# A change to a kernel

A Trainium2 kernel in raw Bass. Each change is traced through the code before it is run; then its result is given, and at the end why.

## The inputs

From the reference program:

~~~python
kernel_name = 'mk_conv_attn_hybrid_d2_conv_nchw256_r4_d4c63b'
~~~

The reference program's inputs, by name, type and shape:

~~~text
x: float32 [4, 64, 16, 16]
L0_conv_proj1_w: float32 [64, 64]
L0_conv_proj1_b: float32 [64]
L0_conv_conv0_w: float32 [64, 1, 5, 5]
L0_conv_conv0_b: float32 [64]
L0_conv_inproj_w: float32 [64, 64]
L0_conv_inproj_b: float32 [64]
L0_conv_dw_w: float32 [64, 1, 3, 3]
L0_conv_dw_b: float32 [64]
L0_conv_ln_g: float32 [64]
L0_conv_ln_b: float32 [64]
L0_conv_off_w: float32 [64, 144]
L0_conv_off_b: float32 [144]
L0_conv_mask_w: float32 [64, 72]
L0_conv_mask_b: float32 [72]
L0_conv_outproj_w: float32 [64, 64]
L0_conv_outproj_b: float32 [64]
L0_conv_conv_w: float32 [64, 64]
L0_conv_conv_b: float32 [64]
L0_conv_proj2_w: float32 [64, 64]
L0_conv_proj2_b: float32 [64]
L1_attn_att_w: float32 [192]
L1_attn_z_w: float32 [64, 128]
L1_attn_z_b: float32 [64]
L1_attn_r_w: float32 [64, 128]
L1_attn_r_b: float32 [64]
L1_attn_f_w: float32 [64, 128]
L1_attn_f_b: float32 [64]
L1_ffn_router_w: float32 [8, 64]
L1_ffn_w1: float32 [8, 64, 64]
L1_ffn_b1: float32 [8, 64]
L1_ffn_w2: float32 [8, 64, 64]
L1_ffn_b2: float32 [8, 64]
~~~

## The kernel

This version passes the check below. Parts that the changes do not touch are left out, as marked.

~~~python
from contextlib import ExitStack
import concourse.bass as bass
from concourse import mybir
ALU = mybir.AluOpType
ACT = mybir.ActivationFunctionType
AX_X = mybir.AxisListType.X
F32 = mybir.dt.float32
BF16 = mybir.dt.bfloat16
I32 = mybir.dt.int32
P = 128
B, C, H, W = 4, 64, 16, 16
BL = 2
BH = B // BL
# ... lines 14 to 16 left out
G, GC, K3 = 8, 8, 3
NPT = K3 * K3
XL = 4
XQ = W // XL
XG = XL * G
VW = XL * C
OM = 3 * G * NPT
E = 8
EP = E // 2
K5 = 5
UP, HP = W + 4, W + 2
VP = W + 4
VWX = XL + 4
# ... lines 30 to 33 left out
AR = 3
POOLED = (3, 4)
WARM = {"projection": 8, "conv5": 2, "weights": 8, "close_l0": 2, "route": 4}
QB = 4
PARTS = 3
# ... lines 39 to 56 left out
def conv_attn_moe(nc, A_x, A_w, v_dram, out):
    ctx = ExitStack()
    with ctx:
        def sb(name, shape, dt=F32):
            return ctx.enter_context(nc.sbuf_tensor(name, shape, dt))
        def sem(name):
            return ctx.enter_context(nc.semaphore(name))
        wts = sb("wts", [P, NCOL])
        def w(name, a=0, b=None, p0=0, p1=P):
            at, width = COL[name]
            return wts[p0:p1, at + a:at + (width if b is None else b)]
        def half(bh):
            return bh * 64, bh * 64 + 64
        x_in = sb("x_in", [P, BL, HW])
        ones = sb("ones", [PARTS, P], BF16)
# ... lines 72 to 79 left out
        pick_b = sb("pick_b", [PARTS * E, EP * P], BF16)
        ident_b = sb("ident_b", [P, P], BF16)
        b_row = sb("b_row", [PARTS, C + OM], BF16)
        b_row_rest = sb("b_row_rest", [PARTS, 2, C + OM])
        b_row_part = sb("b_row_part", [PARTS, 2, C + OM], BF16)
        b2_parts = sb("b2_parts", [PARTS * E, PARTS, C], BF16)
        b2_rest = sb("b2_rest", [PARTS * E, 2, C])
# ... lines 87 to 89 left out
        h_dense = sb("h_dense", [P, BL, HW])
        b_dwc = sb("b_dwc", [P, 1])
        ln_room = sb("ln_room", [P, 4 * BL, HW])
        sq, lnv, rstd, xn = (ln_room[:, i * BL:(i + 1) * BL, :] for i in range(4))
# ... lines 94 to 100 stand in the diff
        psum_p = sb("psum_p", [P, BL, XG])
        rsum = sb("rsum", [P, BL, XG])
        hat = sb("hat", [P, BL, K3, 2, NPT * XG])
        o_abs = sb("o_abs", [P, BL, 2 * NPT * XG])
        a5_rows_sb = o_abs[:, :, 0:len(POOLED) * K5 * XG].rearrange("p b (y c) -> p b y c", y=len(POOLED))
        over_sum = sb("over_sum", [P, BL])
        far = sb("far", [1, BL], I32)
        ym = sb("ym", [P, BL, K3, NPT * XG])
        terms = sb("terms", [P, BL, K3, K3, NPT * XG])
        diag_room = terms[:, :, :, :, :].rearrange("p b x y c -> p (b x y c)")
        diag5 = diag_room[:, 0:PE5 * TILE].rearrange("p (k n) -> p k n", k=PE5)
        diag3 = diag_room[:, PE5 * TILE:(PE5 + PE3) * TILE].rearrange("p (k n) -> p k n", k=PE3)
        prod = sb("prod", [P, BL, K5, K5, VW])
# ... lines 114 to 116 left out
        samp = sb("samp", [P, BL, VW])
# ... lines 118 to 121 left out
        s_pos = sb("s_pos", [P, BL, 2, NPT * XG])
        s_hy = sb("s_hy", [P, NPT * XG])
        s_hx = sb("s_hx", [P, NPT * XG])
        s_min = sb("s_min", [P, NPT * XG])
        s_v = sb("s_v", [P, W * C])
        zeros = s_v[:, 0:B * VP * VP * C // P]
        s_term = sb("s_term", [P, VW])
        s_out = sb("s_out", [P, VW])
        slow_mark = sb("slow_mark", [1, BL])
        taken = {"prod": 0, "terms": 0}
# ... lines 132 to 175 left out
        NT = IT * BH
# ... lines 177 to 180 left out
        p1 = sb("p1", [P, BL, NT, E])
# ... lines 182 to 197 left out
        ps = ctx.enter_context(nc.psum_tensor("ps", [P, BL * QB, 512], F32))
        def bank(bl, i):
            return ps[:, bl * QB + i, :]
# ... lines 201 to 234 left out
        sq1_done = sem("sq1_done")
        var1_done = sem("var1_done")
        ln1_done = sem("ln1_done")
        rstd1_done = sem("rstd1_done")
# ... lines 239 to 248 stand in the diff
        psum_done = sem("psum_done")
        a5_copied = sem("a5_copied")
        pool_prod_done = sem("pool_prod_done")
        slabs_done = sem("slabs_done")
# ... lines 253 to 255 left out
        ym_done = sem("ym_done")
        terms_done = sem("terms_done")
        over_done = sem("over_done")
# ... lines 259 to 317 left out
        gelu_done = sem("gelu_done")
        spread_done = sem("spread_done")
        hcmb_done = sem("hcmb_done")
        y_done = sem("y_done")
# ... lines 322 to 328 stand in the diff
        slow_loaded = [sem(f"slow_loaded{bl}") for bl in range(BL)]
        def grid(ap):
            return ap.rearrange("p (y x) -> p y x", y=H)
        def tokens(tile, bl, bh, xl):
            p0, p1_ = half(bh)
            return tile[p0:p1_, bl, xl:HW:XL]
        def row_group(r):
            return r * TILE, r * TILE + TILE
        def tap5_out(r, t):
            o0, o1 = row_group(t)
            return ps[o0:o1, r, :].rearrange("p (b y x) -> p b y x", b=BL, y=H)
        def tap3_out(bl, r, t):
            o0, o1 = row_group(t)
            return grid(ps[o0:o1, QB * (1 - bl) + r, 0:HW])
        def tap5_banks(bl, first, last):
            return ps[:, first:last, bl * HW:(bl + 1) * HW]
        def tap3_banks(bl, first, last):
            at = QB * (1 - bl)
            return ps[:, at + first:at + last, 0:HW]
        def h_ps(bl):
            return ps[:, (QB, 0)[bl], (HW, 0)[bl]:(HW, 0)[bl] + HW]
# ... lines 350 to 356 left out
        def hid_in(bl, ep):
            at = ep % 2 * HW
            return ps[:, bl * QB:bl * QB + BH, at:at + HW]
        def expert(n):
            return n // 4 * 2 + n % 2, n // 2 % BL
        def spread_bank(n):
            return bank(n % 2, 2) if n // 2 != 2 else bank(0, n % 2)
        def slab_bank(bl, r):
            return ps[:, ((2, 3, 6, 7), (0, 1, 5, 7))[bl][r], 0:VW]
# ... lines 366 to 377 stand in the diff
            i, at = (0, first) if first < AR else (1, first - AR)
            return bank(bl, i)[:, at * K5 * XG:(at + last - first) * K5 * XG].rearrange(
                "p (y x c) -> p y x c", x=K5, c=XG)
        block = ctx.enter_context(nc.Block())
        @block.sync
        def _(sp):
            sp.dma_start(x_in[:, :, :], A_x).then_inc(x_loaded, 16)
            for i in (1, 3):
                sp.dma_start(wts[:, CUTS[i]:CUTS[i + 1]], A_w[:, CUTS[i]:CUTS[i + 1]]).then_inc(w_loaded[i], 16)
            sp.wait_ge(zeros_set, 1)
            sp.dma_start(v_dram.rearrange("b y x c -> (b y x c)").rearrange("(p n) -> p n", p=P),
                         zeros[:, :]).then_inc(v_cleared, 16)
            sp.wait_ge(v_cleared, 16)
            for bl in range(BL):
                sp.wait_ge(v_copied, bl + 1)
                for bh in range(BH):
                    p0, p1_ = half(bh)
                    inside = v_dram[BL * bh + bl, 2:2 + H, 2:2 + W, :].rearrange("y (q x) c -> y q (x c)", q=XQ)
# ... lines 396 to 407 stand in the diff
            sp.wait_ge(out_stored, 16 * BL)
        @block.gpsimd
        def _(pool):
            g = nc.gpsimd
            g.memset(upad[:, :, :, :], 0.0).then_inc(pads_zero, 1)
            g.memset(ones[:, :], 1.0).then_inc(ones_set, 1)
# ... lines 414 to 419 left out
            g.tensor_tensor(diag3[:, :, :], ident4[:, :].unsqueeze(1).broadcast_to([P, PE3, TILE]),
                            w("w3", 0, PE3).unsqueeze(2).broadcast_to([P, PE3, TILE]), ALU.mult).then_inc(diag3_set, 1)
            pool.wait_ge(center4_cleared, 1)
            blocks = center4[:, :, :].rearrange("p i c -> p (i c)")
            own = bass.AP(blocks.tensor, blocks.offset, [list(blocks.ap[0]), [C + TILE, 2], [1, TILE]])
            g.tensor_scalar(own, ident4[:, :].unsqueeze(1).broadcast_to([P, 2, TILE]), -1.0 / C, None,
# ... lines 426 to 431 stand in the diff
            left = w("b_row", p1=PARTS)
            for i in range(PARTS - 1):
                if i:
# ... lines 435 to 437 left out
                g.tensor_scalar(b_row_rest[:, i, :], b_row_part[:, i, :], w("later", i, i + 1, 0, PARTS), None,
                                ALU.mult).then_inc(b_row_step, 1)
                pool.wait_ge(b_row_step, 3 * i + 2)
                g.tensor_tensor(b_row_rest[:, i, :], b_row_rest[:, i, :], left, ALU.add).then_inc(b_row_step, 1)
                left = b_row_rest[:, i, :]
            pool.wait_ge(b_row_step, 3 * PARTS - 3)
            g.tensor_copy(b_row[:, :], left).then_inc(b_row_step, 1)
            pool.wait_ge(w_loaded[4], 16)
            g.tensor_copy(pick_b[:, :], w("pick", p1=PARTS * E)).then_inc(pick_set, 1)
            g.tensor_copy(ident_b[:, :], w("ident")).then_inc(pick_set, 1)
            left = w("b2", p1=PARTS * E)
            for i in range(PARTS):
                if i:
                    pool.wait_ge(b2_step, 2 * i)
                g.tensor_copy(b2_parts[:, i, :], left).then_inc(b2_step, 1)
                if i < PARTS - 1:
                    pool.wait_ge(b2_step, 2 * i + 1)
# ... lines 455 to 461 stand in the diff
                weights = a5_rows_sb[:, bl, dy - AR, :].rearrange("p (d x) -> p d x", d=K5)
# ... lines 463 to 469 stand in the diff
            for bl in range(BL):
                pool.wait_ge(far_set, bl + 1)
                is_far = pool.value_load(far[0:1, bl:bl + 1], min_val=0, max_val=1)
# ... lines 473 to 480 stand in the diff
                    g.tensor_tensor(points(pos), points(pos), base, ALU.add)
                    pool.drain()
                    g0 = COL["grid"][0]
                    def hats(dst, axis, coordinate):
                        at = wts[:, bass.ds(g0 + coordinate, 1)].broadcast_to([P, NPT * XG])
                        g.tensor_tensor(dst, s_pos[:, bl, axis, :], at, ALU.subtract)
                        pool.drain()
                        g.tensor_scalar(s_min[:, :], dst, 0.0, None, ALU.min)
                        pool.drain()
                        g.tensor_scalar(dst, dst, 0.0, None, ALU.max)
                        pool.drain()
                        g.tensor_tensor(dst, s_min[:, :], dst, ALU.subtract)
                        pool.drain()
                        g.tensor_scalar(dst, dst, 1.0, 0.0, ALU.add, ALU.max)
                        pool.drain()
                    with pool.Fori(0, H) as y:
                        for bh in range(BH):
                            p0, p1_ = half(bh)
                            row = v_dram[BL * bh + bl].rearrange("y x c -> y (x c)")[bass.ds(y + 2, 1),
                                                                                      2 * C:(2 + W) * C]
                            pool.dma_start(s_v[p0:p1_, :], row.broadcast_to([64, W * C])).then_inc(slow_loaded[bl], 16)
                        hats(s_hy[:, :], 1, y)
                        pool.wait_ge(slow_loaded[bl], 16 * BH * (y + 1))
                        g.tensor_tensor(s_hy[:, :], s_hy[:, :], prob[:, bl, :], ALU.mult)
                        pool.drain()
                        with pool.Fori(0, W) as x:
                            hats(s_hx[:, :], 0, x)
                            g.tensor_tensor(s_hx[:, :], s_hx[:, :], s_hy[:, :], ALU.mult)
                            pool.drain()
                            for a, b, n in ((0, 4, 4), (0, 2, 2), (0, 1, 1), (0, 8, 1)):
                                into = s_hx[:, a * XG:(a + n) * XG]
                                g.tensor_tensor(into, into, s_hx[:, b * XG:(b + n) * XG], ALU.add)
# ... lines 513 to 527 left out
            for bl in range(BL):
                pool.wait_ge(x2_done, bl + 1)
                pool.wait_ge(t2_done, bl + 1)
                g.tensor_tensor(base_out[:, bl, :], t2[:, bl, :], x2[:, bl, :], ALU.add).then_inc(base_done, 1)
        @block.scalar
        def _(act):
# ... lines 534 to 541 left out
            for bl in range(BL):
                act.wait_ge(proj1_done, bl + 1)
                a.activation(upad[:, bl, 2:2 + H, 2:2 + W], grid(bank(bl, 0)[:, 0:HW]), ACT.Gelu,
                             bias=w("b_proj1")).then_inc(u_ready, 1)
            a.preload_act_table_set(LN_EXP)
            act.wait_ge(taps5_done, 1)
            for bl in range(BL):
                a.activation(by_tap5[:, bl, 0:TG // 2, :], tap5_banks(bl, 0, TG // 2), ACT.Copy).then_inc(out5_act, 1)
            act.wait_ge(combos_done, 1)
            act.wait_ge(w_loaded[1], 16)
            a.activation(w_oc[:, :], bank(1, 2)[:, HW:HW + P], ACT.Copy)
            a.activation(b_oc[:, :], bank(1, 2)[:, HW + P:HW + P + 1], ACT.Identity, bias=w("b_conv"))
            a.activation(b_dwc[:, :], bank(1, 2)[:, HW + P + 1:HW + P + 2], ACT.Copy)
            a.activation(router_c[:, :], bank(1, 3)[:, HW + P:HW + P + BH * E], ACT.Copy)
            a.activation(w2c[:, :], bank(1, 3)[:, HW:HW + P], ACT.Copy).then_inc(combos_copied, 1)
            for bl in range(BL):
                act.wait_ge(h_ready, bl + 1)
                a.activation(grid(h_dense[:, bl, :]), hpad[:, bl, 1:1 + H, 1:1 + W], ACT.Copy).then_inc(h_copied, 1)
            for bl in range(BL):
                act.wait_ge(taps3_done, bl + 1)
                a.activation(by_tap3[:, bl, 0:TG // 2, :], tap3_banks(bl, 0, TG // 2), ACT.Copy).then_inc(out3_act, 1)
            def square(bl, src, dst, ready, done, bias=0.0):
                act.wait_ge(ready, bl + 1)
                a.activation(dst[:, bl, :], src, ACT.Square, bias=bias).then_inc(done, 1)
            def inverse_std(bl, log, dst, ready, between, done, src=None):
                act.wait_ge(ready, bl + 1)
                a.activation(log[:, bl, :], bank(bl, 1)[:, 0:HW] if src is None else src, ACT.Ln,
                             bias=w("eps")).then_inc(between, 1)
                act.wait_ge(between, bl + 1)
                a.activation(dst[:, bl, :], log[:, bl, :], ACT.Exp, scale=-0.5).then_inc(done, 1)
# ... lines 572 to 575 left out
            a.preload_act_table(ACT.Gelu)
            for bl in range(BL):
                act.wait_ge(xn_done, bl + 1)
                a.activation(x1[:, bl, :], xn[:, bl, :], ACT.Gelu, bias=w("b_ln"),
# ... lines 580 to 610 stand in the diff
                a.activation(a5_rows_sb[:, bl, :, :].rearrange("p y c -> p (y c)"),
                             bank(bl, 1)[:, 0:len(POOLED) * K5 * XG], ACT.Copy).then_inc(a5_copied, 1)
            def copy_slabs(bl, half_):
                act.wait_ge(slabs_done, bl + 1)
                a.activation(by_slab[:, bl, 2 * half_:2 * half_ + 2, :], slab_pair(bl, half_),
                             ACT.Copy).then_inc(slabs_act, 1)
            def samples(bl):
                act.wait_ge(sT_done, bl + 1)
                a.activation(samp_t[:, bl, :].rearrange("p (q x) -> p x q", x=XL),
                             bank(bl, 3)[:, 0:HW].rearrange("p (x q) -> p x q", x=XL), ACT.Copy).then_inc(sT_copied, 1)
            def copy_tokens(bl):
                act.wait_ge(xtok_done, bl + 1)
                both_it = bank(bl, 2).rearrange("p (t c) -> p t c", t=IT)
                a.activation(a_col[:, bl, :, :], both_it[:, :, P:P + BH], ACT.Copy).then_inc(acol_copied, 1)
                a.activation(xh_tok[:, bl, :, :], both_it[:, :, 0:P], ACT.Copy).then_inc(xtok_copied, 1)
            def softmax_exp(bl):
                act.wait_ge(nbias_done, bl + 1)
                for bh in range(BH):
                    for it in range(IT):
                        a.activation(pr[:, bl, bh * IT + it, :], bank(bl, bh)[:, it * HW:(it + 1) * HW], ACT.Exp,
                                     bias=nbias[:, bl, it, bh:bh + 1],
                                     accum_out=prsum[:, bl, it, bh:bh + 1]).then_inc(exp_done, 1)
            def copy_turned(bl):
                act.wait_ge(pT_done, 2 * bl + 1)
                a.activation(prT[:, bl, 0, :], bank(bl, 0), ACT.Copy).then_inc(pT_copied_act, 1)
            def copy_att(bl):
                act.wait_ge(att_done, bl + 1)
                a.activation(att[:, bl, :], bank(bl, 2)[:, HW:2 * HW], ACT.Copy).then_inc(att_copied, 1)
            def gates(bl):
                act.wait_ge(gates_done, 2 * bl + 1)
                a.activation(rt[:, bl, :], bank(bl, 3)[:, HW:2 * HW], ACT.Tanh, bias=half_rf[:, 0:1],
                             scale=0.5).then_inc(r_done, 1)
                a.activation(zt[:, bl, :], bank(bl, 3)[:, 0:HW], ACT.Tanh, bias=w("b_z")).then_inc(z_done, 1)
# ... lines 644 to 651 stand in the diff
            copy_slabs(0, 0)
            copy_slabs(1, 0)
            samples(0)
            samples(1)
# ... lines 656 to 677 left out
            for bl in range(BL):
                act.wait_ge(gap_done, bl + 1)
                a.activation(lead[:, bl, :], gap[:, bl, :], ACT.Tanh, scale=-0.5).then_inc(lead_done, 1)
            for n in range(EP * BL):
                ep, bl = expert(n)
                act.wait_ge(hid_done, n // 2 + 1)
                a.activation(h_act[:, bl, ep, :].rearrange("p (b n) -> p b n", b=BH), hid_in(bl, ep), ACT.Gelu,
                             bias=w("b1", ep, ep + 1)).then_inc(gelu_done, 1)
        @block.vector
        def _(dve):
# ... lines 688 to 690 left out
            v.tensor_tensor(ident4[:, :], w("ident2", 0, TILE), w("ident2", TILE, C), ALU.add).then_inc(ident4_set, 1)
            dve.wait_ge(ident4_set, 1)
            v.tensor_tensor(diag5[:, :, :], ident4[:, :].unsqueeze(1).broadcast_to([P, PE5, TILE]),
                            w("w5", 0, PE5).unsqueeze(2).broadcast_to([P, PE5, TILE]), ALU.mult).then_inc(diag5_set, 1)
            def taps(bl, first, side, acc, padded, weights, bias, step):
                for n, k in enumerate(range(first, side * side)):
                    src = padded[:, bl, k // side:k // side + H, k % side:k % side + W]
                    if n == 0:
                        v.tensor_scalar(grid(acc[:, bl, :]), src, w(weights, k, k + 1), w(bias), ALU.mult,
                                        ALU.add).then_inc(step, 1)
                    else:
                        dve.wait_ge(step, bl * (side * side - first) + n)
                        v.scalar_tensor_tensor(out=grid(acc[:, bl, :]), in0=src, scalar=w(weights, k, k + 1),
                                               in1=grid(acc[:, bl, :]), op0=ALU.mult, op1=ALU.add).then_inc(step, 1)
            def add_taps(bl):
                dve.wait_ge(conv5_done, bl + 1)
                dve.wait_ge(acc5_step, (bl + 1) * (K5 * K5 - PE5))
                v.tensor_tensor(hpad[:, bl, 1:1 + H, 1:1 + W], grid(h_ps(bl)), grid(acc5[:, bl, :]),
                                ALU.add).then_inc(h_ready, 1)
            for bl in range(BL):
                dve.wait_ge(u_ready, bl + 1)
                taps(bl, PE5, K5, acc5, upad, "w5", "b_conv0", acc5_step)
# ... lines 713 to 721 left out
            def normed1(bl):
                dve.wait_ge(rstd1_done, bl + 1)
                dve.wait_ge(combos_copied, 1)
                v.scalar_tensor_tensor(out=xn[:, bl, :], in0=d1_ps(bl), scalar=b_dwc[:, 0:1], in1=rstd[:, bl, :],
                                       op0=ALU.add, op1=ALU.mult).then_inc(xn_done, 1)
            normed1(0)
            normed1(1)
            for bl in range(BL):
# ... lines 730 to 760 stand in the diff
            def inverse_sums(bl):
                dve.wait_ge(psum_done, bl + 1)
                v.reciprocal(rsum[:, bl, :], psum_p[:, bl, :]).then_inc(rsum_done, 1)
            def copy_slabs(bl, half_):
                dve.wait_ge(slabs_done, bl + 1)
# ... lines 766 to 772 stand in the diff
                v.tensor_tensor(prod[:, bl, dy, :, :].rearrange("p d (x c) -> p d x c", c=GC), win,
                                a5_rows(bl, dy, dy + 1)[:, 0].unsqueeze(3).broadcast_to([P, K5, XG, GC]),
                                ALU.mult).then_inc(prod_done, 1)
            def flags(bl):
                dve.wait_ge(over_total, bl + 1)
                v.tensor_scalar(far[:, bl:bl + 1], bank(bl, 2)[0:1, 0:1], 0.0, None, ALU.is_gt).then_inc(far_set, 1)
            def normalise(bl):
                dve.wait_ge(sum_done, bl + 1)
                dve.wait_ge(rsum_done, bl + 1)
                v.tensor_tensor(samp[:, bl, :].rearrange("p (x c) -> p x c", c=GC),
                                bank(bl, 2)[:, 0:VW].rearrange("p (x c) -> p x c", c=GC),
                                rsum[:, bl, :].unsqueeze(2).broadcast_to([P, XG, GC]), ALU.mult).then_inc(samp_done, 1)
            def gate_u(bl):
# ... lines 786 to 788 left out
                v.scalar_tensor_tensor(out=grid(zu[:, bl, :]), in0=grid(bank(bl, 2)[:, 0:HW]), scalar=b_oc[:, 0:1],
                                       in1=upad[:, bl, 2:2 + H, 2:2 + W], op0=ALU.add,
                                       op1=ALU.mult).then_inc(zu_done, 1)
            def copy_t0(bl):
                dve.wait_ge(t0_done, bl + 1)
                dve.wait_ge(xb_ready, 1)
                v.tensor_tensor(t0[:, bl, :], bank(bl, 2)[:, 0:HW], xb[:, bl, :], ALU.add).then_inc(t0_copied, 1)
            def normed2(bl):
                dve.wait_ge(rstd2_done, bl + 1)
                v.tensor_tensor(xh[:, bl, :], bank(bl, 3)[:, 0:HW], rstd2[:, bl, :], ALU.mult).then_inc(xh_done, 1)
                dve.wait_ge(xh_done, bl + 1)
                v.tensor_scalar(q[:, bl, :], xh[:, bl, :], w("wc"), w("wb"), ALU.mult, ALU.add).then_inc(q_done, 1)
            def score_max(bl):
# ... lines 802 to 807 left out
                v.tensor_tensor(a_max[:, bl, :, :], smax[:, bl, :, :], a_col[:, bl, :, :],
                                ALU.add).then_inc(amax_done, 1)
                dve.wait_ge(amax_done, bl + 1)
                v.tensor_tensor(nbias[:, bl, :, :], a_col[:, bl, :, :], a_max[:, bl, :, :],
                                ALU.subtract).then_inc(nbias_done, 1)
            def t0_xh(bl):
                dve.wait_ge(t0_copied, bl + 1)
                dve.wait_ge(xh_done, bl + 1)
                v.scalar_tensor_tensor(out=t0h[:, bl, :], in0=xh[:, bl, :], scalar=0.5, in1=t0[:, bl, :], op0=ALU.mult,
                                       op1=ALU.add).then_inc(t0h_done, 1)
            def inverse_rows(bl):
                for bh in range(BH):
# ... lines 820 to 822 left out
                    for it in range(IT):
                        v.tensor_scalar(norm[:, bl, bh * IT + it, :], w("ident"), prinv[:, bl, it, bh:bh + 1], None,
                                        ALU.mult).then_inc(norm_done, 1)
# ... lines 826 to 828 left out
            def gated(bl):
                dve.wait_ge(r_done, bl + 1)
                v.scalar_tensor_tensor(out=rx_[:, bl, :], in0=rt[:, bl, :], scalar=0.5, in1=xh[:, bl, :], op0=ALU.mult,
                                       op1=ALU.mult).then_inc(rx_done, 1)
                dve.wait_ge(rx_done, bl + 1)
                dve.wait_ge(t0h_done, bl + 1)
                v.tensor_tensor(gsum[:, bl, :], rx_[:, bl, :], t0h[:, bl, :], ALU.add).then_inc(gsum_done, 1)
                dve.wait_ge(z_done, bl + 1)
                dve.wait_ge(f_done, bl + 1)
                v.scalar_tensor_tensor(out=fz_[:, bl, :], in0=ft[:, bl, :], scalar=1.0, in1=zt[:, bl, :], op0=ALU.add,
                                       op1=ALU.mult).then_inc(fz_done, 1)
                dve.wait_ge(fz_done, bl + 1)
                dve.wait_ge(gsum_done, bl + 1)
                v.scalar_tensor_tensor(out=t2[:, bl, :], in0=fz_[:, bl, :], scalar=0.5, in1=gsum[:, bl, :],
                                       op0=ALU.mult, op1=ALU.add).then_inc(t2_done, 1)
# ... lines 844 to 859 stand in the diff
            inverse_sums(1)
            copy_slabs(1, 1)
            normalise(0)
            normalise(1)
# ... lines 864 to 886 left out
            def over_e(t, bl):
                return t[:, bl, :].unsqueeze(2).broadcast_to([P, NT, E])
# ... lines 889 to 895 left out
            for bl in range(BL):
                dve.wait_ge(route_step[bl], 1)
                v.tensor_tensor(rsub[:, bl, :, :], logits(bl), over_e(rmax, bl), ALU.subtract).then_inc(rsub_done, 1)
# ... lines 899 to 911 left out
            for bl in range(BL):
                normed3(bl)
                dve.wait_ge(rstd_turned, bl + 1)
                v.tensor_tensor(gap[:, bl, :], m2[:, bl, :], rstd_tok(bl), ALU.mult).then_inc(gap_done, 1)
# ... lines 916 to 923 left out
            for bl in range(BL):
                dve.wait_ge(route_step[bl], steps[0])
                v.tensor_tensor(cparts[:, bl, :, 2, :], crest[:, bl, :, :], cparts[:, bl, :, 1, :],
                                ALU.subtract).then_inc(comb_done, 1)
            for bl in range(BL):
                dve.wait_ge(combT_done, bl + 1)
                v.tensor_copy(comb_t[:, bl, :],
                              bank(bl, 2).bitcast(BF16)[0:PARTS * E, 0:BH * HW]).then_inc(combT_copied, 1)
            for n in range(EP * BL):
# ... lines 933 to 937 left out
                v.tensor_tensor(h_cmb[:, bl, ep % 2, :], h_act[:, bl, ep, :], spread_bank(n),
                                ALU.mult).then_inc(hcmb_done, 1)
            for bl in range(BL):
                dve.wait_ge(base_done, bl + 1)
                dve.wait_ge(y_done, 2 * EP - 2 + 2 * bl)
                v.tensor_tensor(res[:, bl, :], bank(bl, 3)[:, 0:HW], base_out[:, bl, :], ALU.add).then_inc(res_done, 1)
        @block.tensor
        def _(pe):
            def mm(out_, lhsT, rhs, start=True, stop=True):
                return nc.tensor.matmul(out_, lhsT, rhs, start=start, stop=stop, skip_group_check=True)
# ... lines 948 to 957 left out
            def conv5():
                for step in range(PE5 // TG):
                    for r in range(TG):
                        p0, p1_ = row_group(r)
# ... lines 962 to 974 left out
            def conv3(bl):
                pe.wait_ge(h_ready, bl + 1)
                for first in range(0, PE3, TG):
                    for r in range(TG):
                        p0, p1_ = row_group(r)
# ... lines 980 to 984 left out
            def sum_taps3(bl):
# ... lines 986 to 988 left out
                for part in range(2):
                    for bh in range(BH):
                        o0, o1 = half(bh)
# ... lines 992 to 1006 left out
            def values(bl):
                pe.wait_ge(h_copied, bl + 1)
                mm(bank(bl, 0)[:, 0:VW].rearrange("p (x c) -> p x c", c=C), ones[:, :],
                   b_row[:, 0:C].unsqueeze(1).broadcast_to([PARTS, XL, C]), True, False)
                for xl in range(XL):
                    for bh in range(BH):
                        p0, p1_ = half(bh)
                        last = mm(bank(bl, 0)[p0:p1_, xl * C:(xl + 1) * C], tokens(h_dense, bl, bh, xl),
# ... lines 1015 to 1030 stand in the diff
            conv5()
            combos()
            sum_taps5(0)
            sum_taps5(1)
# ... lines 1035 to 1037 left out
            conv3(1)
            sum_taps3(0)
            sum_taps3(1)
            pe.wait_ge(w_loaded[2], 16)
            pe.wait_ge(ones_set, 1)
            pe.wait_ge(b_row_step, 3 * PARTS - 2)
            variance1(0)
            offset_bias(0)
            variance1(1)
            values(0)
            values(1)
            offsets(0)
            offset_bias(1)
            offsets(1)
# ... lines 1052 to 1073 stand in the diff
                if dy in POOLED:
                    pe.wait_ge(pool_prod_done, len(POOLED) * bl + POOLED.index(dy) + 1)
                else:
                    pe.wait_ge(prod_done, (K5 - len(POOLED)) * bl + dy + 1)
                for dx in range(K5):
                    n = at * K5 + dx
                    o0, o1 = row_group(n % TG)
                    for r in groups:
                        p0, p1_ = row_group(r)
                        last = mm(slab_bank(bl, r)[o0:o1, :], ident4[p0:p1_, :], prod[p0:p1_, bl, dy, dx, :],
                                  n < TG, n >= K5 * K5 - TG)
                if at == K5 - 1:
                    last.then_inc(slabs_done, 1)
            def window_sum(bl):
# ... lines 1088 to 1090 left out
                if bl:
                    pe.wait_ge(a5_copied, BL)
                    pe.wait_ge(prod_done, K5 - len(POOLED))
# ... lines 1094 to 1099 left out
                for at in range(first, K5):
# ... lines 1101 to 1109 left out
            def to_channels(bl):
                pe.wait_ge(samp_done, bl + 1)
                pe.wait_ge(slow_done, bl + 1)
                for xl in range(XL):
                    for bh in range(BH):
                        p0, p1_ = half(bh)
# ... lines 1116 to 1127 left out
            def variance(bl, tile, ready, done):
                pe.wait_ge(ready, bl + 1)
                mm(bank(bl, 1)[:, 0:HW], w("mean"), tile[:, bl, :]).then_inc(done, 1)
            def scores(bl, it):
# ... lines 1132 to 1134 left out
                for m in range(2):
                    for bh in range(BH):
                        p0, p1_ = half(bh)
# ... lines 1138 to 1159 left out
            def attend(bl):
                pe.wait_ge(pT_copied_act, bl + 1)
                pe.wait_ge(pT_copied_dve, bl + 1)
                for jt in range(IT):
                    for bh in range(BH):
                        p0, p1_ = half(bh)
                        last = mm(bank(bl, 2)[p0:p1_, HW:2 * HW], xh_tok[:, bl, jt, p0:p1_],
# ... lines 1167 to 1180 left out
                pe.wait_ge(gsum_done, bl + 1)
                mm(bank(bl, 0)[:, 0:HW], w("center"), gsum[:, bl, :], True, False)
                pe.wait_ge(fz_done, bl + 1)
                mm(bank(bl, 0)[:, 0:HW], cenh[:, :], fz_[:, bl, :], False, True).then_inc(d3_done, 1)
# ... lines 1185 to 1193 stand in the diff
            sum_slabs(1)
            to_channels(0)
            project(0)
            to_channels(1)
# ... lines 1198 to 1230 left out
            def hidden(pair, bl):
# ... lines 1232 to 1235 left out
                for ep in (2 * pair, 2 * pair + 1):
                    for bh in range(BH):
                        p0, p1_ = half(bh)
# ... lines 1239 to 1252 left out
            def bias2(bl):
                pe.wait_ge(b2_step, 2 * PARTS - 1)
                for i in range(PARTS):
                    for bh in range(BH):
                        p0, p1_ = half(bh)
# ... lines 1258 to 1268 left out
            def second(n):
                ep, bl = expert(n)
                pe.wait_ge(hcmb_done, n + 1)
                for bh in range(BH):
                    p0, p1_ = half(bh)
# ... lines 1274 to 1306 left out
def _packed(i):
# ... lines 1308 to 1343 left out
    rows = np.arange(P)[:, None]
# ... lines 1345 to 1351 left out
    def order(off, mask):
        off = off.reshape(-1, G, NPT, 2).transpose(0, 3, 2, 1).reshape(-1, 2 * NPT * G)
# ... lines 1354 to 1356 left out
    b_row = np.concatenate([g[L0 + "inproj_b"][None], order(g[L0 + "off_b"][None], g[L0 + "mask_b"][None])], 1)
    f["b_row"] = top(np.tile(b_row, (PARTS, 1)))
# ... lines 1359 to 1363 left out
    for bh in range(BH):
# ... lines 1365 to 1383 left out
def kernel(**inputs):
# ... lines 1385 to 1395 left out
    v_dram = nc.dram_tensor("v_padded", (B, VP, VP, C), F32, kind="Internal").ap()
# ... lines 1397 to 1401 left out
~~~

## The check

Each version is built for the chip and then run in the instruction-level simulator with its race detector on. The run must end, and the outputs must be finite and agree with the reference within bounds. A version can fail by a data race, a semaphore race, a deadlock, NaN or inf, wrong values, a read of memory that it has not written, or a refusal by the build. The simulator fills memory that was never written with NaN and refuses most reads of bytes that still belong to an earlier tile. The race detector takes semaphore waits and drains, with what follows from them, as order. Queue order serves between TensorE's matmuls and transposes, except in the row-tile case below; on another engine it does not order a compute instruction's write after an earlier compute instruction's read, whatever the distance. It also counts as data races, when nothing orders them, two engines on one PSUM bank and 32-partition quadrant, reads included; two matmuls from different row tiles of one tiling mode into one bank and quadrant; and two Pool instructions in which different Q7 cores both read or both write the same 16 partitions, the cores being counted from each operand's start partition. A wait on an engine's compute instruction covers its earlier compute instructions. Most reads of SBUF or PSUM bytes last written under another tensor's name are refused, padding included.

## Change 1, to the kernel above

~~~diff
--- before.py
+++ after.py
@@ -94,7 +94,8 @@
         x1 = sb("x1", [P, BL, HW])
         v_tok = sb("v_tok", [P, BL, VW])
         v_win = sb("v_win", [P, BL, K5, VWX * C])
-        lg = sb("lg", [P, BL, NPT, XG])
+        past = sb("past", [P, BL, 2 * NPT * XG])
+        minus_ident = sb("minus_ident", [P, P])
         lmax = sb("lmax", [P, BL, XG])
         lsub = sb("lsub", [P, BL, NPT, XG])
         prob = sb("prob", [P, BL, NPT * XG])
@@ -239,10 +240,14 @@
         xn_done = sem("xn_done")
         x1_done = sem("x1_done")
         off_done = sem("off_done")
-        lg_copied = sem("lg_copied")
+        off_y_done = sem("off_y_done")
+        mask_done = sem("mask_done")
         abs_done = sem("abs_done")
         hats_y_done = sem("hats_y_done")
-        hats_done = sem("hats_done")
+        near_x_done = sem("near_x_done")
+        off_saved = sem("off_saved")
+        minus_ident_set = sem("minus_ident_set")
+        near_term_done = sem("near_term_done")
         lmax_done = sem("lmax_done")
         lsub_done = sem("lsub_done")
         prob_done = sem("prob_done")
@@ -322,7 +327,6 @@
         res_done = sem("res_done")
         out_stored = sem("out_stored")
         w_loaded = [sem(f"w_loaded{i}") for i in range(len(CUTS) - 1)]
-        near_hat = [sem(f"near_hat{bl}") for bl in range(BL)]
         route_step = [sem(f"route_step{bl}") for bl in range(BL)]
         v_stored = [sem(f"v_stored{bl}") for bl in range(BL)]
         v_windowed = [sem(f"v_windowed{bl}") for bl in range(BL)]
@@ -366,12 +370,12 @@
         def slab_pair(bl, half_):
             first, step = (((2, 1), (6, 1)), ((0, 1), (5, 2)))[bl][half_]
             return ps[:, first:first + step + 1:step, 0:VW]
-        def om_ps(bl):
-            return ps[:, bl * QB + 2:bl * QB + 4, :].rearrange("p b (k c) -> p (b k) c", k=2)
-        def off_ps(bl):
-            return om_ps(bl)[:, :, 0:2 * NPT * G].rearrange("p x (q g) -> p q x g", g=G)
+        def om_ps(bl, kind):
+            return bank(bl, (3, 2, 1)[kind])[:, 0:NPT * XG]
+        def off_ps(bl, axis):
+            return om_ps(bl, axis)
         def msk_ps(bl):
-            return om_ps(bl)[:, :, 2 * NPT * G:OM].rearrange("p x (q g) -> p q x g", g=G)
+            return om_ps(bl, 2)
         def points(ap):
             return ap.rearrange("p (q x g) -> p q x g", x=XL, g=G)
         def a5_rows(bl, first, last):
@@ -396,12 +400,12 @@
                     sp.dma_start(inside, v_tok[p0:p1_, bl, :]).then_inc(v_stored[bl], 16)
             for bl in range(BL):
                 sp.wait_ge(v_stored[bl], 16 * BH)
-                for dy in range(K5):
-                    for bh in range(BH):
-                        p0, p1_ = half(bh)
-                        rows = bass.AP(v_dram.tensor, v_dram[BL * bh + bl, dy].offset,
-                                       [[VP * C, H], [VW, XQ], [1, VWX * C]])
-                        sp.dma_start(v_win[p0:p1_, bl, dy, :], rows).then_inc(v_windowed[bl], 16)
+                for bh in range(BH):
+                    p0, p1_ = half(bh)
+                    for q_ in range(XQ):
+                        cells = bass.AP(v_dram.tensor, v_dram[BL * bh + bl, 0].offset + q_ * VW,
+                                        [[VP * C, H], [VP * C, K5], [1, VWX * C]])
+                        sp.dma_start(v_win[p0 + q_:p1_:XQ, bl, :, :], cells).then_inc(v_windowed[bl], 16)
             for bl in range(BL):
                 sp.wait_ge(res_done, bl + 1)
                 sp.dma_start(out[:, bl * HW:(bl + 1) * HW], res[:, bl, :]).then_inc(out_stored, 16)
@@ -426,6 +430,7 @@
                             ALU.add).then_inc(center4_set, 1)
             for i, name in enumerate(("b_r", "b_f")):
                 g.tensor_scalar(half_rf[:, i:i + 1], w(name), 0.5, None, ALU.mult).then_inc(half_set, 1)
+            g.tensor_scalar(minus_ident[:, :], w("ident"), -1.0, None, ALU.mult).then_inc(minus_ident_set, 1)
             g.tensor_scalar(cenh[:, :], w("center"), 0.5, None, ALU.mult).then_inc(cenh_set, 1)
             g.tensor_scalar(xb[:, :, :], x_in[:, :, :], w("b_proj2"), None, ALU.add).then_inc(xb_ready, 1)
             pool.wait_ge(w_loaded[2], 16)
@@ -455,7 +460,7 @@
                     g.tensor_tensor(b2_rest[:, i, :], left, b2_parts[:, i, :], ALU.subtract).then_inc(b2_step, 1)
                     left = b2_rest[:, i, :]
             def products(bl, dy):
-                pool.wait_ge(v_windowed[bl], 16 * BH * K5)
+                pool.wait_ge(v_windowed[bl], 16 * BH * XQ)
                 pool.wait_ge(a5_copied, bl + 1)
                 row = v_win[:, bl, dy, 0:VW]
                 win = bass.AP(row.tensor, row.offset, [list(row.ap[0]), [C, K5], [GC, XG], [1, GC]])
@@ -463,7 +468,14 @@
                 g.tensor_tensor(prod[:, bl, dy, :, :].rearrange("p d (x c) -> p d x c", c=GC), win,
                                 weights.unsqueeze(3).broadcast_to([P, K5, XG, GC]),
                                 ALU.mult).then_inc(pool_prod_done, 1)
-            pool.wait_ge(terms_done, K3 * BL)
+            def near_terms(bl):
+                pool.wait_ge(ym_done, bl + 1)
+                pool.wait_ge(near_x_done, bl + 1)
+                g.tensor_tensor(terms[:, bl, 1, :, :], ym[:, bl, :, :],
+                                hat[:, bl, 1, 0, :].unsqueeze(1).broadcast_to([P, K3, NPT * XG]),
+                                ALU.mult).then_inc(near_term_done, 1)
+            near_terms(0)
+            near_terms(1)
             for bl in range(BL):
                 for dy in POOLED:
                     products(bl, dy)
@@ -473,8 +485,7 @@
                 with pool.If(is_far > 0):
                     pool.wait_ge(samp_done, bl + 1)
                     pos = s_pos[:, bl, :, :].rearrange("p c n -> p (c n)")
-                    g.tensor_tensor(pos, hat[:, bl, 2, :, :].rearrange("p c n -> p (c n)"),
-                                    hat[:, bl, 0, :, :].rearrange("p c n -> p (c n)"), ALU.subtract)
+                    pool.wait_ge(off_saved, 2 * bl + 2)
                     g.memset(s_out[:, :], 0.0)
                     pool.drain()
                     base = w("base").rearrange("p (q x) -> p q x", x=XL).unsqueeze(3).broadcast_to([P, 2 * NPT, XL, G])
@@ -580,31 +591,34 @@
                              scale=w("g_ln")).then_inc(x1_done, 1)
             a.preload_act_table_set(LN_EXP)
             def over(bl):
-                act.wait_ge(abs_done, bl + 1)
-                a.activation(s_pos[:, bl, :, :].rearrange("p c n -> p (c n)"), o_abs[:, bl, :], ACT.Relu,
-                             bias=w("minus_one"), accum_out=over_sum[:, bl:bl + 1]).then_inc(over_done, 1)
-            def hats(bl):
+                act.wait_ge(abs_done, 2 * bl + 2)
+                a.activation(past[:, bl, :], o_abs[:, bl, :], ACT.Relu, bias=w("minus_one"),
+                             accum_out=over_sum[:, bl:bl + 1]).then_inc(over_done, 1)
+            def axis_abs(bl, axis, src):
+                a.activation(o_abs[:, bl, axis * NPT * XG:(axis + 1) * NPT * XG], src, ACT.Abs).then_inc(abs_done, 1)
+            def near_hat(bl, axis, abs_, done):
+                act.wait_ge(abs_done, abs_)
+                a.activation(hat[:, bl, 1, axis, :], o_abs[:, bl, axis * NPT * XG:(axis + 1) * NPT * XG], ACT.Identity,
+                             bias=w("one"), scale=-1.0).then_inc(done, 1)
+            def save_off(bl, axis):
+                a.activation(s_pos[:, bl, axis, :], off_ps(bl, axis), ACT.Copy).then_inc(off_saved, 1)
+            def hats_y(bl):
+                act.wait_ge(off_y_done, bl + 1)
+                axis_abs(bl, 1, off_ps(bl, 1))
+                a.activation(hat[:, bl, 2, 1, :], off_ps(bl, 1), ACT.Relu).then_inc(hats_y_done, 1)
+                a.activation(hat[:, bl, 0, 1, :], off_ps(bl, 1), ACT.Relu, scale=-1.0).then_inc(hats_y_done, 1)
+                near_hat(bl, 1, 2 * bl + 1, hats_y_done)
+            def hats_x(bl):
                 act.wait_ge(off_done, bl + 1)
-                a.activation(lg[:, bl, :, :].rearrange("p q (x g) -> p q x g", g=G), msk_ps(bl),
-                             ACT.Copy).then_inc(lg_copied, 1)
-                a.activation(points(o_abs[:, bl, :]), off_ps(bl), ACT.Abs).then_inc(abs_done, 1)
-                def far_hats(axis, done):
-                    off = off_ps(bl)[:, axis * NPT:(axis + 1) * NPT]
-                    a.activation(points(hat[:, bl, 2, axis, :]), off, ACT.Relu).then_inc(done, 1)
-                    a.activation(points(hat[:, bl, 0, axis, :]), off, ACT.Relu, scale=-1.0).then_inc(done, 1)
-                far_hats(1, hats_y_done)
-                if bl:
-                    act.wait_ge(abs_done, bl + 1)
-                    a.activation(hat[:, bl, 1, :, :].rearrange("p c n -> p (c n)"), o_abs[:, bl, :], ACT.Identity,
-                                 bias=w("one"), scale=-1.0).then_inc(near_hat[bl], 1)
-                    far_hats(0, hats_done)
-                    over(0)
-                    over(1)
+                save_off(bl, 0)
+                act.wait_ge(off_saved, 2 * bl + 1)
+                axis_abs(bl, 0, s_pos[:, bl, 0, :])
+                near_hat(bl, 0, 2 * bl + 2, near_x_done)
+                save_off(bl, 1)
+            def mask_exp(bl):
                 act.wait_ge(lsub_done, bl + 1)
                 a.activation(prob[:, bl, :], lsub[:, bl, :, :].rearrange("p q x -> p (q x)"),
                              ACT.Exp).then_inc(prob_done, 1)
-                if bl == 0:
-                    far_hats(0, hats_done)
             def copy_a5(bl):
                 act.wait_ge(over_done, bl + 1)
                 act.wait_ge(a5_done, bl + 1)
@@ -644,8 +658,14 @@
                 act.wait_ge(gates_done, 2 * bl + 2)
                 a.activation(ft[:, bl, :], bank(bl, 2)[:, 0:HW], ACT.Tanh, bias=half_rf[:, 1:2],
                              scale=0.5).then_inc(f_done, 1)
-            hats(0)
-            hats(1)
+            hats_y(0)
+            mask_exp(0)
+            hats_x(0)
+            hats_y(1)
+            hats_x(1)
+            over(0)
+            over(1)
+            mask_exp(1)
             copy_a5(0)
             copy_a5(1)
             copy_slabs(0, 1)
@@ -730,31 +750,26 @@
                 dve.wait_ge(v_done, bl + 1)
                 v.tensor_copy(v_tok[:, bl, :], bank(bl, 0)[:, 0:VW]).then_inc(v_copied, 1)
             def softmax(bl):
-                dve.wait_ge(lg_copied, bl + 1)
-                v.tensor_reduce(lmax[:, bl, :], lg[:, bl, :, :].rearrange("p q x -> p x q"), AX_X,
+                dve.wait_ge(mask_done, bl + 1)
+                v.tensor_reduce(lmax[:, bl, :], msk_ps(bl).rearrange("p (q x) -> p x q", q=NPT), AX_X,
                                 ALU.max).then_inc(lmax_done, 1)
                 dve.wait_ge(lmax_done, bl + 1)
-                v.tensor_tensor(lsub[:, bl, :, :], lg[:, bl, :, :],
+                v.tensor_tensor(lsub[:, bl, :, :], msk_ps(bl).rearrange("p (q x) -> p q x", q=NPT),
                                 lmax[:, bl, :].unsqueeze(1).broadcast_to([P, NPT, XG]),
                                 ALU.subtract).then_inc(lsub_done, 1)
-                if bl == 0:
-                    dve.wait_ge(abs_done, bl + 1)
-                    v.tensor_scalar(hat[:, bl, 1, :, :].rearrange("p c n -> p (c n)"), o_abs[:, bl, :], -1.0, 1.0,
-                                    ALU.mult, ALU.add).then_inc(near_hat[bl], 1)
             def masked_hats(bl):
-                dve.wait_ge(near_hat[bl], 1)
-                dve.wait_ge(hats_y_done, 2 * bl + 2)
+                dve.wait_ge(hats_y_done, K3 * (bl + 1))
                 dve.wait_ge(prob_done, bl + 1)
                 v.tensor_tensor(ym[:, bl, :, :], hat[:, bl, :, 1, :],
                                 prob[:, bl, :].unsqueeze(1).broadcast_to([P, K3, NPT * XG]),
                                 ALU.mult).then_inc(ym_done, 1)
-            def window_terms(bl, jx):
+            def far_terms(bl, jx):
                 dve.wait_ge(ym_done, bl + 1)
-                if jx != 1:
-                    dve.wait_ge(hats_done, 2 * bl + 2)
-                v.tensor_tensor(terms[:, bl, jx, :, :], ym[:, bl, :, :],
-                                hat[:, bl, jx, 0, :].unsqueeze(1).broadcast_to([P, K3, NPT * XG]),
-                                ALU.mult).then_inc(terms_done, 1)
+                dve.wait_ge(off_saved, 2 * bl + 1)
+                v.scalar_tensor_tensor(out=terms[:, bl, jx, :, :],
+                                       in0=off_ps(bl, 0).unsqueeze(1).broadcast_to([P, K3, NPT * XG]), scalar=0.0,
+                                       in1=ym[:, bl, :, :], op0=ALU.min if jx == 0 else ALU.max,
+                                       op1=ALU.mult).then_inc(terms_done, 1)
             def mask_sums(bl):
                 v.tensor_reduce(psum_p[:, bl, :], prob[:, bl, :].rearrange("p (q x) -> p x q", q=NPT), AX_X,
                                 ALU.add).then_inc(psum_done, 1)
@@ -766,7 +781,7 @@
                 v.tensor_copy(by_slab[:, bl, 2 * half_:2 * half_ + 2, :], slab_pair(bl, half_)).then_inc(slabs_dve, 1)
             def products(bl, dy):
                 if dy == 0:
-                    dve.wait_ge(v_windowed[bl], 16 * BH * K5)
+                    dve.wait_ge(v_windowed[bl], 16 * BH * XQ)
                     dve.wait_ge(a5_done, bl + 1)
                 row = v_win[:, bl, dy, 0:VW]
                 win = bass.AP(row.tensor, row.offset, [list(row.ap[0]), [C, K5], [GC, XG], [1, GC]])
@@ -844,16 +859,20 @@
             def normed3(bl):
                 dve.wait_ge(rstd3_done, bl + 1)
                 v.tensor_tensor(x2[:, bl, :], bank(bl, 0)[:, 0:HW], rstd3[:, bl, :], ALU.mult).then_inc(x2_done, 1)
-            for bl in range(BL):
-                softmax(bl)
-                masked_hats(bl)
-                for jx in (1, 0, 2):
-                    window_terms(bl, jx)
-            flags(0)
-            flags(1)
+            softmax(0)
+            masked_hats(0)
+            far_terms(0, 0)
+            softmax(1)
+            far_terms(0, 2)
+            masked_hats(1)
+            far_terms(1, 0)
+            far_terms(1, 2)
             for bl in range(BL):
                 for dy in range(K5 - len(POOLED)):
                     products(bl, dy)
+                    if bl and not dy:
+                        flags(0)
+                        flags(1)
             mask_sums(0)
             mask_sums(1)
             inverse_sums(0)
@@ -1015,16 +1034,25 @@
                                   w("inproj", p0=p0, p1=p1_), False, True)
                 last.then_inc(v_done, 1)
             def offset_bias(bl):
-                for i in range(2):
-                    mm(om_ps(bl)[:, 2 * i:2 * i + 2, 0:OM], ones[:, :],
-                       b_row[:, C:C + OM].unsqueeze(1).broadcast_to([PARTS, 2, OM]), True, False)
+                for kind in range(3):
+                    if kind == 2:
+                        pe.wait_ge(xn_done, BL)
+                    rows = b_row[:, C + kind * NPT * G:C + (kind + 1) * NPT * G].rearrange("p (q g) -> p q g", g=G)
+                    mm(om_ps(bl, kind).rearrange("p (q x g) -> p q x g", x=XL, g=G), ones[:, :],
+                       rows.unsqueeze(2).broadcast_to([PARTS, NPT, XL, G]), True, False)
             def offsets(bl):
                 pe.wait_ge(x1_done, bl + 1)
-                for xl in range(XL):
-                    for bh in range(BH):
-                        p0, p1_ = half(bh)
-                        last = mm(om_ps(bl)[p0:p1_, xl, 0:OM], tokens(x1, bl, bh, xl), w("offmask", p0=p0, p1=p1_),
-                                  False, True)
+                for kind in (1, 2, 0):
+                    for xl in range(XL):
+                        for bh in range(BH):
+                            p0, p1_ = half(bh)
+                            into = om_ps(bl, kind).rearrange("p (q x g) -> p q x g", x=XL, g=G)[p0:p1_, :, xl, :]
+                            last = mm(into, tokens(x1, bl, bh, xl),
+                                      w("offmask", kind * NPT * G, (kind + 1) * NPT * G, p0, p1_), False, True)
+                    if kind == 1:
+                        last.then_inc(off_y_done, 1)
+                    if kind == 2:
+                        last.then_inc(mask_done, 1)
                 last.then_inc(off_done, 1)
             pe.wait_ge(diag5_set, 1)
             pe.wait_ge(u_ready, 2)
@@ -1052,22 +1080,29 @@
             def window_weights(bl):
                 pe.wait_ge(v_copied, bl + 1)
                 pe.wait_ge(xn_done, BL)
-                order = (1, 0, 2)
+                pe.wait_ge(minus_ident_set, 1)
+                pe.wait_ge(lsub_done, bl + 1)
+                order = (0, 1, 2)
                 for jx in order:
-                    pe.wait_ge(terms_done, K3 * bl + order.index(jx) + 1)
+                    if jx == 1:
+                        pe.wait_ge(near_term_done, bl + 1)
+                    else:
+                        pe.wait_ge(terms_done, 2 * bl + jx // 2 + 1)
+                    unit = minus_ident[:, :] if jx == 0 else w("ident")
                     for jy in range(K3):
                         term = terms[:, bl, jx, jy, :].rearrange("p (i j c) -> p j i c", i=K3, j=K3)
                         cut = AR - jy
-                        last = mm(a5_rows(bl, jy, AR)[:, :, jx:jx + K3, :], w("ident"), term[:, 0:cut],
+                        last = mm(a5_rows(bl, jy, AR)[:, :, jx:jx + K3, :], unit, term[:, 0:cut],
                                   jx == order[0] and jy == 0, jx == order[-1] and jy == K3 - 1)
                         if jy:
-                            last = mm(a5_rows(bl, AR, AR + jy)[:, :, jx:jx + K3, :], w("ident"), term[:, cut:K3],
+                            last = mm(a5_rows(bl, AR, AR + jy)[:, :, jx:jx + K3, :], unit, term[:, cut:K3],
                                       jx == order[0] and jy == 1,
                                       jx == order[-1] and jy == K3 - 1)
                 last.then_inc(a5_done, 1)
             def flags(bl):
                 pe.wait_ge(over_done, bl + 1)
-                pe.wait_ge(hats_done, 2 * bl + 2)
+                pe.wait_ge(terms_done, 2 * bl + 2)
+                pe.wait_ge(off_saved, 2 * bl + 2)
                 mm(bank(bl, 2)[0:1, 0:1], over_sum[:, bl:bl + 1], w("one")).then_inc(over_total, 1)
             def slab_tiles(bl, at, groups):
                 dy = ROWS[bl][at]
@@ -1185,9 +1220,9 @@
             pe.wait_ge(v_copied, BL)
             keep_warm(WARM["weights"], bank(1, 0))
             window_weights(0)
+            window_weights(1)
             flags(0)
             flags(1)
-            window_weights(1)
             window_sum(0)
             window_sum(1)
             sum_slabs(0)
~~~

### Trace

1. Hunks in order.
- SBUF: `lg` goes; `past` [P, 2, 576] and `minus_ident` [P, 128] come.
- Semaphores: `lg_copied`, `hats_done`, `near_hat` go; `off_y_done`, `mask_done`, `near_x_done`, `off_saved`, `minus_ident_set`, `near_term_done` come.
- `om_ps(bl, kind)` now gives 288 columns in bank 3, 2 or 1 for kind 0, 1, 2.
- The `v_win` loads run per (bh, q) instead of per (dy, bh).
- Pool writes `minus_ident` and the middle terms; its slow path takes positions from `s_pos` after `off_saved`.
- ACT: `hats` is split into `hats_y`, `hats_x`, `mask_exp`, `save_off`; `over` writes `past`.
- DVE: softmax reads PSUM; `far_terms` replaces `window_terms`; `flags` moves into the products loop.
- PE: `offset_bias` and `offsets` run per kind; `window_weights` uses `minus_ident`; both `window_weights` calls precede the `flags` calls.

2. Loads into `v_win`. Is the destination right? The old rows were partition y*4+q. Now `v_win[p0 + q_:p1_:XQ, bl, :, :]` takes 16 partitions q_, q_+4, up to q_+60, and the source steps VP*C per y, VP*C per dy, then 512 elements. For q_=3 the run ends at 3*256+512 = 1280 = VP*C, exactly the row end; the last row is y+dy = 15+4 = 19, inside 20. There are 2*4 DMAs per bl, each adding 16, so 128 = `16 * BH * XQ`, which both readers wait for. This holds.

3. Signs of the far terms. With jx=0 the DVE computes min(off, 0)*ym, which is the negative of the old relu(-off)*ym, and PE multiplies by `unit = minus_ident`. With jx=2, max(off, 0)*ym goes with `ident`. `terms_done` counts 2*bl + 1 at jx=0 and 2*bl + 2 at jx=2, which matches `2 * bl + jx // 2 + 1`. DVE order is far(0,0), far(0,2), far(1,0), far(1,2), so the counts are in order. The one PSUM input is `in0`; `in1` is SBUF, which is legal.

4. Banks around the offsets. Does ACT meet DVE on bank 3? ACT's only read there is `save_off(bl, 0)`, and `far_terms` waits `off_saved >= 2*bl + 1`; the ACT increments run (0,0), (0,1), (1,0), (1,1), so that count covers the read. ACT reads of bank 2 in `hats_y` follow `off_y_done`, after PE has left that bank for bank 1 and then 3. DVE reads bank 1 after `mask_done`, while PE moves to bank 3. `window_weights` writes banks 0 and 1 after `lsub_done`. The `flags` matmul into bank 2 waits `off_saved >= 2*bl + 2`, which comes after the ACT reads of that bank.

5. ACT counts. `abs_done`: `hats_y(0)` makes 1, `hats_x(0)` 2, `hats_y(1)` 3, `hats_x(1)` 4, matching the waits 2*bl+1 and 2*bl+2. `hats_y_done` gains three per bl, matching `K3 * (bl + 1)`. `mask_exp(0)` waits only for `softmax(0)`, which waits for `mask_done`, and PE gives that without waiting for ACT inside `offsets(0)`.

6. `minus_ident` reads `w("ident")` before the printed `pool.wait_ge(w_loaded[4], 16)` that stands in front of `ident_b`. Which load holds `ident`? The column layout and the Pool's early waits are left out, so this stays undecided and carries little weight.

7. `offset_bias`. The new lines are `if kind == 2: pe.wait_ge(xn_done, BL)`. BL is 2, so both increments of `xn_done` are needed. Who makes them? `normed1(bl)` on DVE, once per bl, each after `dve.wait_ge(rstd1_done, bl + 1)`. The second therefore needs `rstd1_done >= 2`. On ACT, `inverse_std` raises its `done` only after `act.wait_ge(ready, bl + 1)`; for the first norm the semaphores declared are `sq1_done`, `var1_done`, `ln1_done`, `rstd1_done`, so its second call needs the second variance.

8. Where does PE issue that second variance? The call sequence is unchanged: `variance1(0)`, `offset_bias(0)`, `variance1(1)`, `values(0)`, `values(1)`, `offsets(0)`, `offset_bias(1)`, `offsets(1)`. No hunk lies between the ones before and after that sequence, so no line was moved between them.

9. Run it. PE issues `variance1(0)`: the variance semaphore reaches 1, `rstd1_done` 1, `xn_done` 1. PE enters `offset_bias(0)`: kind 0 into bank 3, kind 1 into bank 2, then kind 2 waits for `xn_done >= 2`. `variance1(1)` stands behind that wait in PE's own instruction stream. ACT waits for the second variance, DVE waits for `rstd1_done` 2, and PE waits for `xn_done` 2. The Trainium skill's architecture page says each engine has its own instruction stream and program counter, synchronizing only by semaphores; its TensorE page says the reorder window pulls only LDWEIGHTS ahead, with MATMULs staying in program order. No later matmul slips past.

10. Can anything else raise `xn_done` to 2? The only printed increment is in `normed1`, and both calls have the `rstd1_done` wait. The bodies of `variance1` and the ACT calls that pass `var1_done` are left out, but the names, the per-bl argument and the counts leave one reading: variance of bl=1 comes from `variance1(1)`. The old `offset_bias` had no wait at all and used banks 2 and 3, so the old order was free of this cycle. The wait was evidently added because the mask bias now goes to bank 1, the first norm's bank.

11. Remaining places. `window_weights` already waited for `xn_done` BL, but after `variance1(1)`. The moved DVE `flags` calls wait for `over_total`; PE's `flags` need only ACT's `over`, `off_saved` and `terms_done`, all earlier than the products. `near_terms` on Pool waits for `ym_done` and `near_x_done`, with no return edge. No second cycle appears.

12. Weighing. The cycle PE `offset_bias(0)` → DVE `normed1(1)` → ACT `inverse_std` for bl=1 → PE `variance1(1)` is closed on every schedule, before any of the new offset code runs. The `ident` load in step 6 is only possible. The forecast is a deadlock.

Verdict before the run: it deadlocks (chance of passing: 5 in 100).

### Result

The version deadlocked.

~~~text
DeadlockException: Deadlock detected!
simulate(): machine quiescent with 52 timeline(s) still parked — deadlock:
  core 0 I-1094: parked on SemWait { wait: SyncWait { sync_type: semaphore, id: 138, ant_name: Some("xn_done"), wait_mode: sem_ge_imm, wait_value: Some(2), wait_reg: None }, receive_overhead_ns: 29 }
  core 0 I-132: parked on SemWait { wait: SyncWait { sync_type: semaphore, id: 159, ant_name: Some("ym_done"), wait_mode: sem_ge_imm, wait_value: Some(1), wait_reg: None }, receive_overhead_ns: 8 }
  core 0 I-415: parked on SemWait { wait: SyncWait { sync_type: semaphore, id: 135, ant_name: Some("var1_done"), wait_mode: sem_ge_imm, wait_value: Some(2), wait_reg: None }, receive_overhead_ns: 8 }
[cut]
~~~

## Trying a fix

Steps 7 to 9 found it. Entry I-1094, parked on `xn_done` at 2, is the kind 2 wait in `offset_bias(0)`; I-415, parked on `var1_done` at 2, is the ACT side waiting for `variance1(1)`. The rest of the message is cut.

~~~diff
--- before.py
+++ after.py
@@ -1071,8 +1071,8 @@
             pe.wait_ge(b_row_step, 3 * PARTS - 2)
             variance1(0)
-            offset_bias(0)
             variance1(1)
             values(0)
             values(1)
+            offset_bias(0)
             offsets(0)
             offset_bias(1)
~~~

With `variance1(1)` issued first, `xn_done` can reach 2 before the bias enters bank 1, and the wait keeps its full count. `values` needs only earlier ACT and Pool work. The remaining risk is hidden: DVE `flags` now reads bank 2 of each `bl` after some products, while `window_sum(0)` may already write slabs there; its left-out lines may or may not wait for `far_set`. A race there would be the next fault. Chance of passing: 72 in 100.

The patched version passed the check.

The run confirms that the new order ends the deadlock; it was not run on a chip. The patch cures the fault and keeps the full count before bank 1. It gives up the early place of kinds 0 and 1 for `bl` 0, which need no `xn_done`; straight after `variance1(1)` would also serve. "`values` needs only earlier ACT and Pool work": `pe.wait_ge(w_loaded[2], 16)`, a load, stands before it too. That I-415 is ACT's wait, and the `far_set` worry, were guesses at left-out lines.

## Why change 1 failed

The rule is that an engine's stream stops at an unmet wait, so nothing that the awaited count depends on, directly or through other engines, may stand behind it. Here `variance1(1)` does not raise `xn_done` itself; it lets ACT and then DVE do so. The Trainium skill's architecture page gives each engine its own stream, synchronized only by semaphores; the cycle itself comes from the code. Before the change, `offset_bias` wrote banks 2 and 3 with no wait, which left `variance1(1)` free to issue. A chip would hang too (not run).

The trace in hindsight. The forecast was right. Steps 7 to 9 decided it; `var1_done` at 2 in the message supports the semaphore that step 7 inferred from the declared names, the calls being left out.

- Step 4, "ACT's only read there": `samples`, `gates`, the `router_c` copy and, for `bl` 0, `copy_slabs` also read bank 3, at other times.
- Step 5, "without waiting for ACT inside `offsets(0)`": `offsets` begins with `pe.wait_ge(x1_done, bl + 1)`, which ACT raises, earlier in its stream.
- Step 11, "need only": PE issues `flags` behind both `window_weights` calls, so it also needs what these wait for, Pool's `near_term_done` included; this closes no cycle.
- Step 12, "before any of the new offset code runs": step 9 itself has PE issue kinds 0 and 1 first.

Step 6's doubt about `ident` rested on left-out lines; the patched version leaves that line alone and passes, which settles it for the check only.

To carry over. When a wait is added inside a helper, find every call of that helper in its engine's stream, and check for each that nothing issued behind the wait is needed, directly or through other engines, to bring the semaphore to the count awaited there.
